# A change to a kernel

A Trainium2 kernel in raw Bass. Each change is traced through the code before it is run; then its result is given, and at the end why.

## The inputs

The reference program's inputs, by name, type and shape:

~~~text
x: float32 [8, 256, 256]
cond_64: float32 [8, 64]
fside_16xSxS_0: float32 [16, 256, 256]
mask_BxS_bk0: bool [8, 256]
L0_cond_wt: float32 [8, 256]
L0_cond_wg: float32 [8, 64]
L0_cond_w_gate: float32 [8, 256, 128]
L0_cond_w_up: float32 [8, 256, 128]
L0_cond_w_down: float32 [8, 128, 256]
L0_cond_sw_gate: float32 [256, 256]
L0_cond_sw_up: float32 [256, 256]
L0_cond_sw_down: float32 [256, 256]
L0_ffn_Wg: float32 [256, 8]
L0_ffn_bg: float32 [8]
L0_ffn_W1: float32 [8, 256, 512]
L0_ffn_b1: float32 [8, 512]
L0_ffn_W2: float32 [8, 512, 256]
L0_ffn_b2: float32 [8, 256]
L1_cond_g_in: float32 [256]
L1_cond_null_attn_bias: float32 [16]
L1_cond_Wq: float32 [256, 1024]
L1_cond_Wkv: float32 [256, 128]
L1_cond_Wo: float32 [1024, 256]
L1_cond_g_out: float32 [256]
L1_ffn_gate_w: float32 [16, 256]
L1_ffn_expert_bias: float32 [16]
L1_ffn_w1: float32 [16, 128, 256]
L1_ffn_b1: float32 [16, 128]
L1_ffn_w2: float32 [16, 256, 128]
L1_ffn_b2: float32 [16, 256]
L1_ffn_w3: float32 [16, 128, 256]
L1_ffn_b3: float32 [16, 128]
L1_ffn_sw1: float32 [256, 256]
L1_ffn_sb1: float32 [256]
L1_ffn_sw2: float32 [256, 256]
L1_ffn_sb2: float32 [256]
L1_ffn_sw3: float32 [256, 256]
L1_ffn_sb3: float32 [256]
~~~

## The kernel

This version passes the check below. Parts that the changes do not touch are left out, as marked.

~~~python
from contextlib import ExitStack
import concourse.bass as bass
from concourse import mybir
F32 = mybir.dt.float32
F16 = mybir.dt.float16
I32 = mybir.dt.int32
U32 = mybir.dt.uint32
U8 = mybir.dt.uint8
ALU = mybir.AluOpType
ACT = mybir.ActivationFunctionType
AX_X = mybir.AxisListType.X
P = 128
BATCH, SEQ, DIM = 8, 256, 256
TOKENS = BATCH * SEQ
TT = TOKENS // P
KD = DIM // P
PAIRS = 2 * TOKENS
RING = 4
ROWS = 8
PAIR = 2
DEEP = 3
ROWS_DEEP = 2 * PAIR * DEEP
HEADS, DH = 16, 64
# ... lines 24 to 30 left out
QUAD = 4
CHUNKS = 2
UNITS = CHUNKS * TT // QUAD
KEPT = 4
# ... lines 35 to 40 stand in the diff
    return not isinstance(s0, int) or 0 <= s0 + off < n
def wait(eng, sem, value):
    if not isinstance(value, int) or value > 0:
        eng.wait_ge(sem, value)
def steps(eng, n, body, lead, lag, first=RING, by=RING):
# ... lines 46 to 57 left out
    def __init__(self, sem, name, depth=RING, part_of=None):
# ... lines 59 to 67 left out
        self.before = list(ring.count)
# ... lines 69 to 71 left out
        self.after = list(ring.count)
class Stage:
    def __init__(self, sem, name, experts, src, loads, eps):
        self.name, self.E, self.NT, self.src, self.loads, self.eps = name, experts, slot_tiles(experts), src, loads, eps
        self.weights_loaded = sem(f"{name}_weights_loaded")
        self.tok_turned = sem(f"{name}_tok_turned")
        self.tokT_ready = sem(f"{name}_tokT_ready")
        self.logits_done = sem(f"{name}_logits_done")
        self.route_step = sem(f"{name}_route_step")
        self.exp_wanted = sem(f"{name}_exp_wanted")
        self.exp_done = sem(f"{name}_exp_done")
# ... lines 83 to 88 stand in the diff
        self.homed = sem(f"{name}_homed") if name == "d" else None
        self.routed = sem(f"{name}_routed")
        self.combined = sem(f"{name}_combined")
# ... lines 92 to 94 left out
        self.name, self.n, self.hw, self.hk, self.kind, self.st = name, n, hw, hk, kind, st
# ... lines 96 to 106 left out
class Shared:
    def __init__(self, sem, name, kept, per_quad, x_of, hT, parts, w_in, w_out, b_in):
# ... lines 109 to 111 left out
        self.part_ready = sem(f"{name}_part_ready")
        self.h_leaky = sem(f"{name}_h_leaky") if b_in is None else None
# ... lines 114 to 116 left out
    def parts_after(self, i):
        return 2 * min(i + 1, KEPT) + max(0, i + 1 - KEPT)
# ... lines 119 to 158 left out
def build(nc, io):
    ctx = ExitStack()
    with ctx:
        def sb(name, shape, dt=F32):
            return ctx.enter_context(nc.sbuf_tensor(name, shape, dt))
        def sem(name):
            return ctx.enter_context(nc.semaphore(name))
        def carve(region, sizes):
            at, parts = 0, []
# ... lines 168 to 181 left out
        a_xT = x2[:, :, :].rearrange("p t n -> p (t n)")
# ... lines 183 to 191 left out
        b_w1, b_w2, b_b1, b_b2 = carve(region_bd, [RING * 1024, 8192, 32, 2048])
        b_w1 = b_w1.rearrange("p (r n) -> p r n", r=RING)
        b_w2 = b_w2.rearrange("p (e k n) -> p e k n", e=8, k=4)
        b_b1 = b_b1.rearrange("p (e n) -> p e n", e=8)
        b_b2 = b_b2.rearrange("p (e n) -> p e n", e=8)
# ... lines 197 to 221 left out
        xT, hT = carve(inner, [DEEP * PAIR * DIM, RING * PAIR * P])
        logitsT = hT.rearrange("p (r n) -> p r n", r=2)
        xT = xT.rearrange("p (r i k n) -> p r i k n", r=DEEP, i=PAIR, k=KD)
        hT = hT.rearrange("p (r i n) -> p r i n", r=RING, i=PAIR)
        b_xT = b_xT.rearrange("p (r k n) -> p r k n", r=2, k=KD)
        b_hT = b_hT.rearrange("p (r n) -> p r n", r=RING)
# ... lines 228 to 233 stand in the diff
        ys = ys.rearrange("p (r n) -> p r n", r=RING)
        d_ys = gat.rearrange("p (r n) -> p r n", r=ROWS)
        gat = gat.rearrange("p (r c n) -> p r c n", r=RING, c=2)
# ... lines 237 to 267 left out
        ident = sb("ident", [P, P])
        before16 = sb("before16", [P, P], F16)
        ones16 = sb("ones16", [P, P], F16)
        iota_p16 = sb("iota_p16", [P, P], F16)
        iota_t = sb("iota_t", [P, 48])
        iota_128 = sb("iota_128", [P, 48])
        token_id1 = sb("token_id1", [P, 2, TT])
# ... lines 275 to 277 left out
        ones_f = sb("ones_f", [P, P])
        a_wt = sb("a_wt", [P, KD, 8])
        b_wg = sb("b_wg", [P, KD, 8])
        b_bg = sb("b_bg", [P, 8])
        d_gw = sb("d_gw", [P, KD, 16])
        d_eb = sb("d_eb", [P, 16])
        condT = sb("condT", [64, BATCH])
        a_wgT = sb("a_wgT", [64, 8])
        cg = sb("cg", [64, BATCH, 8])
        lg_g = sb("lg_g", [P, BATCH, 8])
        g_in = sb("g_in", [P, KD])
        d_sb2 = sb("d_sb2", [P, DIM])
        g_out = sb("g_out", [P, DIM])
        nvb = sb("nvb", [P, DH])
        nv2 = sb("nv2", [P, 1])
        nk2 = sb("nk2", [P, 1])
        nullb = sb("nullb", [P, HEADS])
        mask8 = sb("mask8", [P, BATCH, SEQ], U8)
# ... lines 296 to 305 left out
        psY = ctx.enter_context(nc.psum_tensor("psY", [P, 512], F32))
        psL = ctx.enter_context(nc.psum_tensor("psL", [P, 512], F32))
        psM = ctx.enter_context(nc.psum_tensor("psM", [P, 512], F32))
# ... lines 309 to 327 left out
        consts_made = sem("consts_made")
        first_loaded = sem("first_loaded")
        consts_loaded = sem("consts_loaded")
# ... lines 331 to 368 left out
        A = stage("a", 8, io["x"], 4, 1e-20)
        B = stage("b", 8, y0_dram, 3, 1e-9)
# ... lines 371 to 381 left out
        def shared(name, kept, per_quad, x_of, hT, parts, w_in, w_out, b_in):
# ... lines 383 to 385 left out
        a_xT = a_xT.rearrange("p (k t) -> p k t", k=KD)
# ... lines 387 to 391 left out
        A.shared = shared("as", A.tokT_ready, QUAD, a_x_of, a_hT, a_parts, a_sgu, a_sdown, None)
        B.shared = None
        D.shared = shared("ds", D.tokT_ready, QUAD // QT, d_x_of, d_hT, d_parts, d_s13, d_s2, d_sb13)
        B.token_ready, D.token_ready = A.combined, sem("d_token_ready")
        D.dispatched = Use(RingOf((rows_gathered_deep, ROWS, ROWS_DEEP)), 4 * BATCH)
        A.ffn, B.ffn, D.ffn = fA, fB, fD
# ... lines 398 to 405 left out
        class Experts:
# ... lines 407 to 409 left out
            def fetch(self, s0, o):
                if live(s0, o, self.f.n):
                    self.eng.reg_load(self.registers[o % self.depth], tile_expert[0:1, bass.ds(s0 + o, 1)])
            def of(self, o):
                return self.eng.snap(self.registers[o % self.depth], min_val=0, max_val=self.f.st.E - 1)
        def pe_turn_tokens(pe, st, rows, t, banks, u):
            wait(pe, st.tokT_ready, t - len(banks) + 1)
# ... lines 417 to 422 stand in the diff
                for t in range(QUAD * q, QUAD * q + QUAD):
# ... lines 424 to 441 stand in the diff
            pe.wait_ge(st.token_ready, t + 1)
            pe_turn_tokens(pe, st, xr[:, t % RING, :], t, router_x, t)
        def pe_router_logits(pe, st, w, t):
            pe.wait_ge(st.tokT_ready, t + 1)
            for k in range(KD):
# ... lines 447 to 455 stand in the diff
            oh_et = oh16[:, 0:n].rearrange("p (t e) -> p e t", e=st.E)
            pe.matmul(psM[:, 0:n], before16[:, :], oh_et, start=True, stop=True)
# ... lines 458 to 471 stand in the diff
            if 2 <= i < KEPT + 2:
                pe.wait_ge(sh.part_ready, sh.parts_after(i - 2))
            elif i >= KEPT + 2:
                pe.wait_ge(sh.h_ready, i - 1)
            for n, bank in enumerate((psH, psHT)):
                at = (n * CHUNKS + c) * P
                for k in range(KD):
                    last = pe.matmul(bank[:, c, :], sh.w_in[:, k, at:at + P], sh.x_of(k, q),
                                     start=(k == 0), stop=(k == KD - 1))
            last.then_inc(sh.h_mm, 1)
        def pe_shared_out(pe, sh, q):
            pe.wait_ge(sh.h_ready, CHUNKS * (q + 1))
            for i in range(QUAD):
                t = QUAD * q + i
# ... lines 486 to 489 left out
                last.then_inc(sh.y_mm, 1)
        def pe_route_and_shared(pe, st):
# ... lines 492 to 500 stand in the diff
                t = QUAD * q + i
                if t >= RING:
# ... lines 503 to 507 left out
        def pe_shared_rest_d(pe, sh):
            pe_shared_in(pe, sh, 4)
# ... lines 510 to 516 left out
        def pe_shared_rest_a(pe, sh):
            def turns(first, last):
                pe.wait_ge(sh.y_out, QUAD * turns_behind[first])
# ... lines 520 to 523 left out
            def out(q):
                wait(pe, B.tokT_ready, turned_before[q])
# ... lines 526 to 542 left out
        def act_shared_keep(act, sh, i):
            c = i % CHUNKS
            act.wait_ge(sh.h_mm, i + 1)
            for n, bank in enumerate((psH, psHT)):
                part = sh.parts[:, i, n, :]
                if sh.b_in is None:
                    nc.scalar.copy(part, bank[:, c, :]).then_inc(sh.part_ready, 1)
                else:
                    nc.scalar.activation(part, bank[:, c, :], ACT.Identity, bias=sh.b_in[:, n * CHUNKS + c:n * CHUNKS + c + 1]
                                         ).then_inc(sh.part_ready, 1)
# ... lines 553 to 582 left out
        def dve_shared_kept(dve, sh, i):
            q, c = i // CHUNKS, i % CHUNKS
            gate, up = sh.parts[:, i, 0, :], sh.parts[:, i, 1, :]
            dve.wait_ge(sh.part_ready, sh.gated_after(i))
# ... lines 587 to 591 left out
        def dve_shared_new(dve, sh, i):
            q, c = i // CHUNKS, i % CHUNKS
            gate, up, inner, own = psH[:, c, :], psHT[:, c, :], sh.hT[:, q % 2, c, :], sh.parts[:, i - KEPT, 0, :]
            dve.wait_ge(sh.y_mm, QUAD * (q - 1))
            if sh.b_in is None:
                dve.wait_ge(sh.h_ready, i - KEPT + 1)
                dve.wait_ge(sh.h_mm, i + 1)
                at = KEPT + 2 * (i - KEPT)
                nc.vector.tensor_scalar(own, gate, 0.01, None, ALU.mult).then_inc(sh.h_leaky, 1)
                dve.wait_ge(sh.h_leaky, at + 1)
                nc.vector.tensor_tensor(own, own, gate, ALU.max).then_inc(sh.h_leaky, 1)
                dve.wait_ge(sh.h_leaky, at + 2)
                nc.vector.tensor_tensor(inner, own, up, ALU.mult).then_inc(sh.h_ready, 1)
            else:
                dve.wait_ge(sh.part_ready, sh.gated_after(i))
                nc.vector.scalar_tensor_tensor(out=inner, in0=up, scalar=sh.b_in[:, CHUNKS + c:CHUNKS + c + 1], in1=own,
                                               op0=ALU.add, op1=ALU.mult).then_inc(sh.h_ready, 1)
        def pe_ffn_pairs(pe, f):
            experts = Experts(pe, f)
            def turn(p):
                wait(pe, f.xT_ready, p - DEEP + 1)
# ... lines 613 to 617 left out
            def products_in(p):
                pe.wait_ge(f.xT_ready, p + 1)
                wait(pe, f.h_ready, p - DEEP + 1)
# ... lines 621 to 627 left out
            def products_out(p):
# ... lines 629 to 633 left out
                last.then_inc(f.y_mm, 1)
                for t in f.tiles(p + 1):
                    experts.fetch(0, t)
# ... lines 637 to 642 stand in the diff
                if p + 1 < f.outs:
                    turn(p + 1)
                if p < f.outs:
# ... lines 646 to 683 left out
        def load_broadcast(eng, dst, name, s):
            ap = dst.rearrange("p a n -> p (a n)") if dst.ndim == 3 else dst
            eng.dma_start(ap, io[name].to_broadcast([P, io[name].shape[1]])).then_inc(s, 16)
        def act_router_quads(act, st):
            def logits(q):
                act.wait_ge(logitsT_done, q + 1)
                if q >= 2:
                    act.wait_ge(st.logits_done, QUAD * (q - 1))
                nc.scalar.copy(logitsT[0:st.E, q % 2, :], psH[0:st.E, q % 2, :]).then_inc(logitsT_ready, 1)
            for t in range(TT):
                act.wait_ge(st.tok_turned, t + 1)
# ... lines 695 to 701 stand in the diff
                for t in f.tiles(p):
                    experts.fetch(0, t)
            def place_w(p):
                wait(act, f.h_mm, p - DEEP + 1)
                for t in f.tiles(p):
                    nc.scalar.copy(f.w_ring[:, t % (DEEP * PAIR), :], f.w_of(experts.of(t))).then_inc(f.w_ready, 1)
            def copy_x(p):
                n = len(f.tiles(p))
                act.wait_ge(f.turned, p + 1)
                wait(act, f.h_mm, p - DEEP + 1)
                nc.scalar.copy(xT[:, p % DEEP, 0:n, :, :], pair_x[p % DEEP][:, 0:n, :, :]).then_inc(f.xT_ready, 1)
            def gate(p):
# ... lines 714 to 716 left out
                if f.kind == "leaky":
                    nc.scalar.mul(hT[:, p % RING, 0:n, :], pair_h[p % DEEP][:, 0:n, 0, :], 0.01).then_inc(f.h_pre, 1)
                else:
                    for t in f.tiles(p):
# ... lines 721 to 732 stand in the diff
            for p in range(f.outs):
                if p + 2 < f.outs:
                    copy_x(p + 2)
                fetch(p + 3)
# ... lines 737 to 739 left out
                if f.st is D and p in KEPT_AT:
                    act_shared_silu(act, D.shared, KEPT_AT.index(p))
# ... lines 742 to 788 left out
        def dve_ffn_pairs(dve, f):
# ... lines 790 to 805 left out
            def results(p):
                n, stored = len(f.tiles(p)), f.st.slots_stored
                dve.wait_ge(f.y_mm, p + 1)
                if f.st is D:
                    dst = d_ys[:, PAIR * (p % RING):PAIR * (p % RING) + n, :]
# ... lines 811 to 813 left out
                else:
                    dst = ys[:, PAIR * (p % 2):PAIR * (p % 2) + n, :]
                    if p >= 2:
                        wait_dma(dve, stored, 0, p - 2)
                if f.b_out is None:
                    nc.vector.tensor_copy(dst, pair_y[p % 2][:, 0:n, :]).then_inc(f.y_out, 1)
# ... lines 820 to 824 left out
            def fetch(p):
                if f.b_out is not None:
                    for t in f.tiles(p):
                        experts.fetch(0, t)
            def homes(p):
                for t in f.tiles(p):
                    dve.wait_ge(*rows_landed(f, 0, t))
                n, t, at = len(f.tiles(p)), PAIR * p, PAIR * p % ROWS
                ids = d_rows[:, at:at + n, DIM:DIM + 1].rearrange("p r o -> p (r o)")
                nc.vector.tensor_tensor(home_f[:, t:t + n], ids, inv_c[:, 0, t:t + n], ALU.mult).then_inc(D.homed, 1)
# ... lines 835 to 848 left out
        def dve_route(dve, st):
            E, NT, n = st.E, st.NT, TT * st.E
            count = [0]
            def done(ins):
                count[0] += 1
                ins.then_inc(st.route_step, 1)
                dve.wait_ge(st.route_step, count[0])
            def te(ap):
                return ap[:, 0:n].rearrange("p (t e) -> p t e", e=E)
            def et(ap):
                return ap[:, 0:n].rearrange("p (e t) -> p e t", e=E)
            def as_te(ap):
                return ap[:, 0:n].rearrange("p (e t) -> p t e", e=E)
            def per_token(ap):
                return ap.unsqueeze(2).to_broadcast([P, TT, E])
            v = nc.vector
            lg, key, tmp, oh1, oh2, sc = (te(a) for a in (rt_lg, rt_key, rt_tmp, rt_oh1, rt_oh2, rt_sc))
# ... lines 866 to 872 stand in the diff
            if st is A:
                lb = lg.rearrange("p (b i) e -> p b i e", i=QT)
                pb = psL[:, 0:n].rearrange("p (b i e) -> p b i e", i=QT, e=E)
                for i in range(QT):
                    done(v.tensor_tensor(lb[:, :, i, :], pb[:, :, i, :], lg_g[:, :, :], ALU.add))
            else:
                done(v.tensor_tensor(lg, lps, b_bg[:, :].unsqueeze(1).to_broadcast([P, TT, E]), ALU.add))
            key = lg
            rank = rank8[:, 16 - E:16].unsqueeze(1).to_broadcast([P, TT, E])
# ... lines 882 to 890 left out
            v.tensor_tensor(oh16[:, 0:n].rearrange("p (t e) -> p t e", e=E), oh1, oh2, ALU.add).then_inc(st.onehot_ready, 1)
# ... lines 892 to 903 left out
            done(v.tensor_tensor_scan(end_e, ones_f[:, 0:E], nt_e, 0.0, ALU.mult, ALU.add))
# ... lines 905 to 907 left out
            done(v.tensor_tensor(et(rt_pos), et(rt_pos), base_e.unsqueeze(2).to_broadcast([P, E, TT]), ALU.add))
            chosen = rt_tmp[:, 0:2 * n].rearrange("p (c t e) -> p c t e", c=2, e=E)
            done(v.tensor_tensor(chosen, rt_both[:, :, 0:n].rearrange("p c (t e) -> p c t e", e=E),
                                 as_te(rt_pos).unsqueeze(1).to_broadcast([P, 2, TT, E]), ALU.mult))
            done(v.tensor_reduce(slot_f, chosen.rearrange("p c t e -> p (c t) e"), AX_X, ALU.add))
            slot_i = slot_u[:, :]
# ... lines 914 to 927 stand in the diff
            both, ids, second = home_f[:, 0:NT], psL[:, 0:NT], psL[:, 64:64 + NT]
            if st is B:
                done(v.tensor_copy(both, ids))
                done(v.tensor_tensor(both, both, second, ALU.add))
                ids = both
            v.tensor_scalar(inv[:, 0:NT], ids, -1.0, 0.0, ALU.add, ALU.max).then_inc(st.routed, 1)
            spare = rt_pos[0:1, 0:NT]
            cmp = gat_flat[0:1, 0:NT * (E - 1)].rearrange("p (t e) -> p t e", e=E - 1)
            done(v.tensor_tensor(cmp, end_e[0:1, 0:E - 1].unsqueeze(1).to_broadcast([1, NT, E - 1]),
                                 iota_t[0:1, 0:NT].unsqueeze(2).to_broadcast([1, NT, E - 1]), ALU.is_le))
            done(v.tensor_reduce(spare, cmp, AX_X, ALU.add))
            v.tensor_copy(tile_expert[0:1, 0:NT], spare).then_inc(st.routed, 1)
# ... lines 940 to 959 left out
            dve.wait_ge(st.routed, st.all_routed)
        def act_route(act, st):
# ... lines 962 to 967 stand in the diff
                pool.wait_ge(st.routed, 1)
                if st is B:
                    wait_dmas(pool, st.token_stored)
            for t in range(first, last):
                if st is B and t >= ROWS:
                    pool.wait_ge(f.turned, t - ROWS + 1)
                elif st is A and t >= ROWS_DEEP:
                    pool.wait_ge(f.turned, (t - ROWS_DEEP) // PAIR + 1)
                landed, _ = rows_landed(f, 0, t)
# ... lines 977 to 992 left out
        def sp_load_rows(sp, st):
# ... lines 994 to 996 left out
            at = [sp.alloc_register(f"{f.name}_start{r}") for r in range(RING)]
# ... lines 998 to 1005 left out
        def sp_combine(sp, st):
            def load(t):
                sp.dma_start(gat[:, t % RING, :, :], pair_rows(st, t)).then_inc(st.gathered.sems[t % RING], 16)
            def store(t):
                sp.wait_ge(st.combined, t + 1)
                sp.dma_start(dram_tile(io["out"], t), xr[:, t % RING, :]).then_inc(out_stored.sems[t % RING], 16)
# ... lines 1012 to 1023 left out
        def pool_slots(pool, st, between=None):
# ... lines 1025 to 1045 left out
        def sp_store_slots(sp, st):
            f, tiles = st.ffn, by_tile(st.slot_dram).rearrange("t p d -> p t d")
            for p in range(f.outs):
                n, at = len(f.tiles(p)), PAIR * (p % 2)
# ... lines 1050 to 1076 left out
        def pe_scores(pe, p, j, b):
# ... lines 1078 to 1081 left out
            for i, (a, z) in enumerate(((0, KEYS0), (KEYS0, KEYS))):
                for o in range(2):
                    half = slice(DH * o, DH * o + DH)
# ... lines 1085 to 1094 left out
        def pe_sum(pe, p, j, b):
# ... lines 1096 to 1100 left out
            for n, keys, queries in ((0, 0, slice(0, SEQ)), (1, 1, slice(P, SEQ))):
                at = slice(n * SEQ, n * SEQ + queries.stop - queries.start)
# ... lines 1103 to 1152 left out
        def pe_z_counts(pe, b, bank):
# ... lines 1154 to 1165 left out
            last = pe.matmul(bank[:, 0:32].rearrange("p (i e) -> p i e", i=QT), ones16[:, :], earlier, start=False, stop=True,
                             skip_group_check=True)
# ... lines 1168 to 1178 left out
        def pe_dispatch_end(pe):
            sh = D.shared
            pe_z_logits(pe, BATCH - 2, psX)
            pe.wait_ge(D.weights_loaded, D.loads)
# ... lines 1183 to 1217 left out
                    pe_out(pe, p - 1, (j - 1) % NPAIR, b - (j == 0))
        def batches(eng, batch):
            for b in range(BATCH):
# ... lines 1221 to 1227 stand in the diff
            pe_queries(pe, 1, 1, 0, 0)
            pe_scores(pe, 0, 0, 0)
            batches(pe, pe_batch)
            pe_sum(pe, NPAIR * BATCH - 1, NPAIR - 1, BATCH - 1)
            pe_out(pe, NPAIR * BATCH - 1, NPAIR - 1, BATCH - 1)
        def act_rowsT(act, b, odd):
            act.wait_ge(C.xn_turned, b + 1)
            wait(act, C.kv_mm, b - 1)
            for k in range(KD):
                nc.scalar.activation(c_xnT[:, odd, k, :], rows_x[:, k, :, :].rearrange("p i n -> p (i n)"), ACT.Identity,
                                     scale=g_in[:, k:k + 1]).then_inc(C.xnT_ready, 1)
        def act_mask(act, b):
            wait(act, C.bm_ready, 16 * b)
            m = mask8[:, bass.ds(b, 1), :].rearrange("p o n -> p (o n)")
            for dst, src in ((c_mp[:, 1:KEYS0], m[:, 0:P]), (c_mp[:, KEYS0 + 1:KEYS], m)):
                nc.scalar.activation(dst, src, ACT.Copy, scale=-HIDDEN_KEY, bias=HIDDEN_KEY).then_inc(C.mask_ready, 1)
        def act_queries(act, k, j, new):
# ... lines 1245 to 1248 left out
            nc.scalar.mul(c_qr[:, j % 2, a:z], psY[:, a:z], -(float(DH) ** -0.5)).then_inc(C.qr_ready, 1)
        def act_exp(act, p, j, o):
            act.wait_ge(C.score_ready, 2 * p + o + 1)
            wait(act, C.p_turned, 2 * p + o - 1)
            for i, (a, z) in enumerate(((0, KEYS0), (KEYS0, KEYS))):
                nc.scalar.activation(c_p[:, o, a:z], c_sc[:, o, a:z], ACT.Exp, scale=-1.0,
                                     bias=c_min[:, o, i:i + 1], accum_out=c_sum[:, j % 2, o, i:i + 1]
# ... lines 1256 to 1260 left out
        def act_zT(act, b):
            act.wait_ge(D.tok_turned, b + 1)
            nc.scalar.copy(acc[:, QT * b:QT * b + QT, :].rearrange("p i n -> p (i n)"), psX[:, :]).then_inc(D.tokT_ready, 1)
# ... lines 1264 to 1273 left out
        def act_batch(act, b, odd, first, last):
            for j in range(NPAIR):
# ... lines 1276 to 1287 left out
                if j == 2 and b >= 2:
                    act_zT(act, b - 2)
# ... lines 1290 to 1296 stand in the diff
            act_queries(act, 1, 1, True)
            act_exp(act, 0, 0, 0)
# ... lines 1299 to 1389 left out
        def dve_key(dve, b, bank):
            dve.wait_ge(D.logits_done, b + 1)
            dve_settled(dve)
            logits = bank[:, 0:32].rearrange("p (i e) -> p i e", i=QT)
# ... lines 1394 to 1714 left out
        def pool_biases(pool, t):
# ... lines 1716 to 1718 left out
            if n in (0, 1):
                a = (0, KEYS0)[n]
                pool.tensor_copy(c_bias[:, :, a:a + 1].rearrange("p h o -> p (h o)"), nullb[:, :]).then_inc(C.bias_ready, 1)
# ... lines 1722 to 1748 left out
        def sp_load_d(sp):
            sp.wait_ge(fB.y_out, B.NT)
            for dst, name in ((d_w13, "d_w13"), (d_w2, "d_w2"), (d_s13, "d_s13"), (d_s2, "d_s2"), (d_sb13, "d_sb13"), (d_b13, "d_b13")):
                sp.dma_start(dst, io[name]).then_inc(D.weights_loaded, 16)
# ... lines 1753 to 1755 left out
            sp.dma_start(first_rows, stage_zero.unsqueeze(1).to_broadcast([P, 16, ZROW])).then_inc(D.weights_loaded, 16)
# ... lines 1757 to 1763 left out
        def weighted(st, c, u, t, dst, base):
            return nc.vector.scalar_tensor_tensor(out=dst, in0=gat[:, u, c, :], scalar=gates[:, c, t:t + 1], in1=base,
                                                  op0=ALU.mult, op1=ALU.add)
# ... lines 1767 to 1772 stand in the diff
        @block.sync
        def _(sp):
            x_tiles = io["x"].rearrange("(t p) d -> p t d", p=P)
# ... lines 1776 to 1785 stand in the diff
            sp_store_tokens(sp, A, store_y0)
            sp.wait_ge(fB.turned, RING)
            sp.dma_start(x2[:, :, :], x_tiles).then_inc(x_loaded, 16)
            for n, (dst, name) in enumerate(((c_wq, "c_wq"), (c_wkk, "c_wkk"), (c_wvv, "c_wvv"), (c_wo, "c_wo"))):
                sp.wait_ge(fB.turned, 2 * RING + 2 * n)
                sp.dma_start(dst, io[name]).then_inc(C.loaded, 16)
            bias = io["fside"].rearrange("h (i p) j -> i p h j", p=P)
            sp.dma_start(c_bias[:, :, 1:KEYS0], bias[0, :, :, 0:P]).then_inc(C.loaded, 16)
            sp.wait_ge(fB.turned, 4 * RING)
            sp.dma_start(c_bias[:, :, KEYS0 + 1:KEYS], bias[1]).then_inc(C.loaded, 16)
# ... lines 1796 to 1819 stand in the diff
            act_ffn_pairs(act, fD)
            act_shared_rest_d(act, D.shared)
        n_consts = 16 * (len(small) + len(spread))
        cond_step = sem("cond_step")
        @block.gpsimd
        def _(pool):
            pool.memset(ident[:, :], 0.0).then_inc(consts_made, 1)
            pool.memset(ones_f[:, :], 1.0).then_inc(consts_made, 1)
            pool.memset(minus_half[:, :], -0.5).then_inc(consts_made, 1)
            pool.memset(ones16[:, :], 1.0).then_inc(consts_made, 1)
            pool.memset(not_first[:, :, :], 1.0).then_inc(consts_made, 1)
            pool.iota(iota_p16[:, :], [[1, P]], base=0, channel_multiplier=0, allow_small_or_imprecise_dtypes=True).then_inc(consts_made, 1)
            pool.iota(iota_t[:, :], [[1, 48]], base=0, channel_multiplier=0, allow_small_or_imprecise_dtypes=True).then_inc(consts_made, 1)
            pool.iota(iota_128[:, :], [[P, 48]], base=0, channel_multiplier=0, allow_small_or_imprecise_dtypes=True).then_inc(consts_made, 1)
            pool.iota(token_id1[:, :, :], [[0, 2], [P, TT]], base=1, channel_multiplier=1, allow_small_or_imprecise_dtypes=True).then_inc(consts_made, 1)
            pool.iota(past_row[:, :], [[P, 48]], base=PAIRS + 1, channel_multiplier=1, allow_small_or_imprecise_dtypes=True).then_inc(consts_made, 1)
            pool.iota(rank8[:, :], [[-1, 16]], base=16, channel_multiplier=0, allow_small_or_imprecise_dtypes=True).then_inc(consts_made, 1)
            pool.iota(id_d[:, :, :], [[TOKENS, 2], [P, TT]], base=1, channel_multiplier=1, allow_small_or_imprecise_dtypes=True).then_inc(consts_made, 1)
            pool.iota(region_of[:, :], [[TOKENS, 16]], base=0, channel_multiplier=0, allow_small_or_imprecise_dtypes=True).then_inc(consts_made, 1)
            pool.iota(tile_col[:, 0:1], [[0, 1]], base=0, channel_multiplier=1, allow_small_or_imprecise_dtypes=True).then_inc(consts_made, 1)
            pool.iota(tile_col[:, 1:2], [[0, 1]], base=0, channel_multiplier=P, allow_small_or_imprecise_dtypes=True).then_inc(consts_made, 1)
            pool.memset(prev16[:, :], 0.0).then_inc(consts_made, 1)
            pool.wait_ge(consts_made, 16)
            pool.affine_select(out=ident[:, :], in_=ident[:, :], compare_op=ALU.not_equal, fill=1.0, base=0,
                               pattern=[[-1, P]], channel_multiplier=1).then_inc(consts_made, 1)
            pool.affine_select(out=before16[:, :], in_=ones16[:, :], compare_op=ALU.is_gt, fill=0.0, base=0,
                               pattern=[[1, P]], channel_multiplier=-1).then_inc(consts_made, 1)
            pool.memset(not_first[:, :, 0:1], 0.0).then_inc(consts_made, 1)
            pool_gather_rows(pool, A, 0, ROWS)
            pool_gather_rows(pool, A, ROWS, A.NT)
            pool_gather_results(pool, A)
            pool_gather_rows(pool, B, 0, ROWS)
            pool_slots(pool, B, pool_biases)
            pool_attention(pool)
            pool_scatter_results(pool, D)
# ... lines 1855 to 1876 stand in the diff
            pe.wait_ge(fA.y_out, fA.outs)
            pe_ffn_b(pe, fB)
            pe.wait_ge(fB.y_out, B.NT)
# ... lines 1880 to 1883 left out
            pe.wait_ge(D.shared.part_ready, D.shared.parts_after(KEPT - 1))
# ... lines 1885 to 1888 left out
        def _(dve):
            dve.wait_ge(first_loaded, 16 * len(first))
            for b in range(BATCH):
                last = nc.vector.tensor_scalar(cg[:, b, :], a_wgT[:, :], condT[:, b:b + 1], None, ALU.mult)
            last.then_inc(cond_step, 1)
            dve.wait_ge(cond_step, 2)
            nc.vector.tensor_copy(lg_g[:, :, :].rearrange("p b e -> p (b e)"), psM[:, 0:64]).then_inc(cond_step, 1)
            dve.wait_ge(cond_step, 3)
            dve.wait_ge(consts_made, n_made)
            dve_route(dve, A)
            dve_ffn_pairs(dve, fA)
            def combine_a(first, last):
                for t in range(first, last):
                    u = t % RING
                    wait_dma(dve, A.gathered, t - u, u)
                    dve.wait_ge(A.shared.y_out, t + 1)
                    wait(dve, B.tok_turned, t - RING + 1)
                    wait_slot_free(dve, B.token_stored, t - u, u)
                    weighted(A, 0, u, t, xr[:, u, :], acc[:, t, :]).then_inc(A.combine_step, 1)
                    dve.wait_ge(A.combine_step, t + 1)
                    weighted(A, 1, u, t, xr[:, u, :], xr[:, u, :]).then_inc(A.combined, 1)
# ... lines 1910 to 1919 left out
            dve.wait_ge(consts_loaded, n_consts)
# ... lines 1921 to 2019 left out
def kernel(**inputs):
# ... lines 2021 to 2024 left out
    arrays, io = {}, {}
    for name, a in layout(inputs).items():
        arrays[f"in_{name}"] = a
        io[name] = nc.dram_tensor(f"in_{name}", a.shape, mybir.dt.from_np(a.dtype), kind="ExternalInput").ap()
    io["out"] = nc.dram_tensor("out", (TOKENS, DIM), F32, kind="ExternalOutput").ap()
# ... lines 2030 to 2032 left out
~~~

## The check

Each version is built for the chip and then run in the instruction-level simulator with its race detector on. The run must end, and the outputs must be finite and agree with the reference within bounds. A version can fail by a data race, a semaphore race, a deadlock, NaN or inf, wrong values, a read of memory that it has not written, or a refusal by the build. The simulator fills memory that was never written with NaN and refuses most reads of bytes that still belong to an earlier tile.

## Change 1, to the kernel above

~~~diff
--- before.py
+++ after.py
@@ -35,6 +35,7 @@
 ZROW = DIM + 8
 KEPT_AT = (5, 7, 9, 11)
 EARLY = 8
+FIRST_ROWS = 16
 def slot_tiles(experts):
     return (PAIRS - experts) // P + experts
 def live(s0, off, n):
@@ -83,6 +84,9 @@
         self.onehot_ready = sem(f"{name}_onehot_ready")
         self.prefix_done = sem(f"{name}_prefix_done")
         self.eqrow_ready = sem(f"{name}_eqrow_ready") if name != "d" else None
+        self.rowf_ready = sem(f"{name}_rowf_ready") if name != "d" else None
+        self.eq_ready = sem(f"{name}_eq_ready") if name != "d" else None
+        self.eqrow_other = sem(f"{name}_eqrow_other") if name != "d" else None
         self.inv_done = sem(f"{name}_inv_done") if name != "d" else None
         self.psx_read = sem(f"{name}_psx_read") if name == "d" else None
         self.dest_ready = sem(f"{name}_dest_ready") if name == "d" else None
@@ -228,6 +232,7 @@
         xrT = xrT.rearrange("p (r k n) -> p r k n", r=2, k=KD)
         gat_flat = gat
         rt_lg, rt_key, rt_tmp, rt_oh1, rt_oh2, rt_sc, rt_pos, rt_small = carve(gat, [256] * 8)
+        row_f = rt_small[:, 160:192]
         rt_both = gat[:, 3 * 256:5 * 256].rearrange("p (c n) -> p c n", c=2)
         eq_tile = ys[:, 0:768].bitcast(F16)
         eq_row = work[:, 0:TT * P].bitcast(F16).rearrange("p (k n) -> p k n", k=2 * TT)
@@ -417,6 +422,14 @@
             for k in range(KD):
                 last = pe.transpose(banks[u % len(banks)][:, k, :], rows[:, k * P:(k + 1) * P], ident[:, :])
             last.then_inc(st.tok_turned, 1)
+        def pe_warm(pe):
+            pe.wait_ge(consts_made, 2)
+            for _ in range(8):
+                pe.matmul(psM[:, 0:P], ones_f[:, :], ones_f[:, :], start=True, stop=True)
+        def pe_cond_logits(pe):
+            pe.wait_ge(cond_step, 1)
+            pe.matmul(psM[:, 0:64], ones_f[0:64, :], cg[:, :, :].rearrange("p b e -> p (b e)"), start=True, stop=True
+                      ).then_inc(cond_step, 1)
         def pe_router_quads(pe, st, w):
             def turn_back(q):
                 pe.wait_ge(logitsT_ready, q + 1)
@@ -424,18 +437,30 @@
                     at = (t % QUAD) * P
                     pe.transpose(psL[:, t * st.E:(t + 1) * st.E], logitsT[0:st.E, q % 2, at:at + P], ident[0:st.E, 0:st.E]
                                  ).then_inc(st.logits_done, 1)
+            def direct(q):
+                for t in range(QUAD * q, QUAD * q + QUAD):
+                    pe.wait_ge(st.tokT_ready, t + 1)
+                    for k in range(KD):
+                        last = pe.matmul(psL[:, t * st.E:(t + 1) * st.E], a_xT[:, k, t * P:(t + 1) * P], w[:, k, :],
+                                         start=(k == 0), stop=(k == KD - 1))
+                    last.then_inc(st.logits_done, 1)
             quads = TT // QUAD
-            for q in range(quads + 2):
+            for q in range(quads + 1):
                 if q < quads:
                     pe.wait_ge(x_chunk.sems[q], 16)
                 for t in range(QUAD * q, min(QUAD * q + QUAD, TT)):
                     pe_turn_tokens(pe, st, acc[:, t, :], t, quad_x, t)
-                if 1 <= q <= quads:
+                if q == 1:
+                    pe.wait_ge(first_loaded, 16 * len(first))
+                    pe_cond_logits(pe)
+                if 1 <= q < quads:
                     pe.wait_ge(st.tokT_ready, QUAD * q)
                     for k in range(KD):
                         last = pe.matmul(psH[0:st.E, (q - 1) % 2, :], w[:, k, :],
                                          st.shared.x_of(k, q - 1), start=(k == 0), stop=(k == KD - 1))
                     last.then_inc(logitsT_done, 1)
+                if q == quads:
+                    direct(q - 1)
                 if q >= 2:
                     turn_back(q - 2)
         def pe_router_turn(pe, st, t):
@@ -447,9 +472,6 @@
                 last = pe.matmul(psL[:, t * st.E:(t + 1) * st.E], xrT[:, t % 2, k, :], w[:, k, :],
                                  start=(k == 0), stop=(k == KD - 1))
             last.then_inc(st.logits_done, 1)
-        def pe_keep_clock(pe, n):
-            for _ in range(n):
-                pe.transpose(psY[:, 0:P], ident[:, :], ident[:, :])
         def pe_counts(pe, st):
             n = TT * st.E
             pe.wait_ge(st.onehot_ready, 1)
@@ -458,14 +480,19 @@
             pe.matmul(psM[:, n:2 * n], ones16[:, :], oh_et, start=True, stop=True).then_inc(st.prefix_done, 1)
         def pe_invert(pe, st):
             eq = eq_tile[:, 0:2 * TT * st.NT].rearrange("p (k a) -> p k a", a=st.NT)
-            for k in range(2 * TT):
-                if k % QUAD == 0:
-                    pe.wait_ge(st.eqrow_ready, k // QUAD + 1)
-                at = 64 * (k // TT) if st is B else 0
-                last = pe.matmul(psL[:, at:at + st.NT], eq_row[:, k, :], eq[:, k, :], start=(k == 0), stop=(k % TT == TT - 1),
-                                 skip_group_check=True)
+            half = FIRST_ROWS // QUAD
+            for q in (0, 1, 4, 2, 5, 6, 3, 7):
+                if q < half:
+                    pe.wait_ge(st.eq_ready, 1)
+                    pe.wait_ge(st.eqrow_other, 2 * q + 2)
+                else:
+                    pe.wait_ge(st.eq_ready, 2)
+                    pe.wait_ge(st.eqrow_ready, q - half + 1)
+                for k in range(QUAD * q, QUAD * q + QUAD):
+                    at = 64 * (k // TT) if st is B else 0
+                    last = pe.matmul(psL[:, at:at + st.NT], eq_row[:, k, :], eq[:, k, :], start=(q == 0 and k == 0),
+                                     stop=k == 2 * TT - 1 or (st is B and k == TT - 1), skip_group_check=True)
             last.then_inc(st.inv_done, 1)
-            pe_keep_clock(pe, 28)
         def pe_shared_in(pe, sh, i):
             q, c = i // CHUNKS, i % CHUNKS
             pe.wait_ge(sh.kept, sh.per_quad * (q + 1))
@@ -492,9 +519,10 @@
             sh = st.shared
             pe_shared_in(pe, sh, 0)
             pe_counts(pe, st)
-            for i in range(1, KEPT):
-                pe_shared_in(pe, sh, i)
+            pe_shared_in(pe, sh, 1)
+            pe_shared_in(pe, sh, 2)
             pe_invert(pe, st)
+            pe_shared_in(pe, sh, 3)
         def pe_shared_last(pe, sh, q):
             pe.wait_ge(sh.h_ready, CHUNKS * (q + 1))
             for i in range(QUAD):
@@ -637,6 +665,8 @@
             for t in f.tiles(0):
                 experts.fetch(0, t)
             turn(0)
+            if f.st is A:
+                pe.wait_ge(A.shared.part_ready, A.shared.parts_after(KEPT - 1))
             products_in(0)
             turn(1)
             for p in range(1, f.outs + 2):
@@ -695,7 +725,6 @@
                 nc.scalar.copy(a_xT[:, :, t * P:(t + 1) * P], quad_x[t % QUAD]).then_inc(st.tokT_ready, 1)
                 if t >= QUAD and t % QUAD == QUAD - 1:
                     logits(t // QUAD - 1)
-            logits(TT // QUAD - 1)
         def act_ffn_pairs(act, f):
             experts = Experts(act, f, 2 * RING)
             def fetch(p):
@@ -721,12 +750,15 @@
                         nc.scalar.activation(hT[:, p % RING, t % PAIR, :], pair_h[p % DEEP][:, t % PAIR, 0, :], ACT.Silu,
                                              bias=f.b_in(0, experts.of(t))).then_inc(f.h_pre, 1)
             act.wait_ge(f.st.routed, f.st.tables)
-            for p in range(DEEP):
-                fetch(p)
+            fetch(0)
             if f.st is D:
                 wait_dmas(act, D.dispatched)
             place_w(0)
+            if f.st is A:
+                act_shared_keep(act, A.shared, KEPT - 1)
+            fetch(1)
             copy_x(0)
+            fetch(2)
             place_w(1)
             copy_x(1)
             place_w(2)
@@ -866,7 +898,6 @@
             best, w1, w2, den = (rt_small[:, i * TT:(i + 1) * TT] for i in range(4))
             c_e, nt_e, end_e, base_e = (rt_small[:, 64 + i * 16:64 + i * 16 + E] for i in range(4))
             half = rt_small[:, 128:160]
-            row_f = rt_small[:, 160:192]
             slot_f = rt_small[:, 192:224]
             dve.wait_ge(st.logits_done, TT)
             lps = psL[:, 0:n].rearrange("p (t e) -> p t e", e=E)
@@ -914,14 +945,18 @@
             done(v.tensor_copy(slot_i, slot_f))
             low = half.bitcast(I32)
             done(v.tensor_scalar(low, slot_i.bitcast(I32), P - 1, None, ALU.bitwise_and))
-            done(v.tensor_copy(row_f, low))
+            v.tensor_copy(row_f, low).then_inc(st.rowf_ready, 1)
+            dve.wait_ge(st.rowf_ready, 1)
             done(v.tensor_tensor(slot_f, slot_f, row_f, ALU.subtract))
             eq = eq_tile[:, 0:2 * TT * NT].rearrange("p (k a) -> p k a", a=NT)
-            done(v.tensor_tensor(eq, slot_f.unsqueeze(2).to_broadcast([P, 2 * TT, NT]),
-                                 iota_128[:, 0:NT].unsqueeze(1).to_broadcast([P, 2 * TT, NT]), ALU.is_equal))
-            done(v.tensor_tensor(eq, eq, token_id1[:, :, :].rearrange("p c t -> p (c t)").unsqueeze(2).to_broadcast([P, 2 * TT, NT]),
-                                 ALU.mult))
-            for k in range(0, 2 * TT, QUAD):
+            ids = token_id1[:, :, :].rearrange("p c t -> p (c t)")
+            for c in range(2):
+                ks = slice(c * TT, (c + 1) * TT)
+                done(v.tensor_tensor(eq[:, ks, :], slot_f[:, ks].unsqueeze(2).to_broadcast([P, TT, NT]),
+                                     iota_128[:, 0:NT].unsqueeze(1).to_broadcast([P, TT, NT]), ALU.is_equal))
+                v.tensor_tensor(eq[:, ks, :], eq[:, ks, :], ids[:, ks].unsqueeze(2).to_broadcast([P, TT, NT]), ALU.mult
+                                ).then_inc(st.eq_ready, 1)
+            for k in range(FIRST_ROWS, 2 * TT, QUAD):
                 v.tensor_tensor(eq_row[:, k:k + QUAD, :], row_f[:, k:k + QUAD].unsqueeze(2).to_broadcast([P, QUAD, P]),
                                 iota_p16[:, :].unsqueeze(1).to_broadcast([P, QUAD, P]), ALU.is_equal).then_inc(st.eqrow_ready, 1)
             dve.wait_ge(st.inv_done, 1)
@@ -962,6 +997,15 @@
             n = TT * st.E
             act.wait_ge(st.exp_wanted, 1)
             nc.scalar.activation(rt_sc[:, 0:n], rt_sc[:, 0:n], ACT.Exp, scale=0.5 if st is A else 0.2).then_inc(st.exp_done, 1)
+        def act_rows(act, st):
+            act.wait_ge(st.rowf_ready, 1)
+            for q in range(FIRST_ROWS // QUAD):
+                quad = eq_row[:, QUAD * q:QUAD * q + QUAD, :]
+                for k in range(QUAD * q, QUAD * q + QUAD):
+                    last = nc.scalar.activation(eq_row[:, k, :], iota_p16[:, :], ACT.Square, scale=-1.0, bias=row_f[:, k:k + 1])
+                last.then_inc(st.eqrow_other, 1)
+                act.wait_ge(st.eqrow_other, 2 * q + 1)
+                nc.scalar.activation(quad, quad, ACT.Relu, scale=-1.0, bias=1.0).then_inc(st.eqrow_other, 1)
         def pool_gather_rows(pool, st, first, last):
             f = st.ffn
             if first == 0:
@@ -1221,7 +1265,6 @@
                 batch(eng, b, b % 2, b == 0, b == BATCH - 1)
         def pe_attention(pe):
             pe_null(pe)
-            pe_keep_clock(pe, 64)
             pe_rows(pe, 0)
             pe_kv(pe, 0, 0)
             pe_queries(pe, 0, 0, 0, 0)
@@ -1290,7 +1333,6 @@
                 if j == 7 and last:
                     act_zT(act, b - 1)
         def act_attention(act):
-            nc.scalar.activation(a_wgT[:, :], a_wgT[:, :], ACT.Exp)
             act_rowsT(act, 0, 0)
             act_mask(act, 0)
             act_queries(act, 0, 0, True)
@@ -1767,6 +1809,9 @@
         block = ctx.enter_context(nc.Block())
         out_stored = Use(tokens_stored, TT)
         first = [(a_wt, "a_wt"), (condT, "condT"), (a_wgT, "a_wgT")]
+        small = [(b_wg, "b_wg"), (d_gw, "d_gw"), (g_in, "g_in"),
+                 (nv2, "nv2"), (nk2, "nk2")]
+        spread = [(b_bg, "b_bg"), (d_eb, "d_eb"), (g_out, "g_out"), (d_sb2, "d_sb2"), (nvb, "nvb"), (nullb, "nullb"), (mask8, "mask")]
         def load_all(eng, pairs, s):
             for dst, name in pairs:
                 eng.dma_start(dst[:], io[name]).then_inc(s, 16)
@@ -1776,10 +1821,14 @@
             for q in range(TT // QUAD):
                 sp.dma_start(acc[:, q * QUAD:(q + 1) * QUAD, :], x_tiles[:, q * QUAD:(q + 1) * QUAD, :]
                              ).then_inc(x_chunk.sems[q], 16)
-                if q == 0:
-                    load_all(sp, first, first_loaded)
             for dst, name in ((a_sgu, "a_sgu"), (a_sdown, "a_sdown"), (a_gu, "a_gu"), (a_down, "a_down")):
                 sp.dma_start(dst, io[name]).then_inc(A.weights_loaded, 16)
+            load_all(sp, small, consts_loaded)
+            for dst, name in spread:
+                load_broadcast(sp, dst[:], name, consts_loaded)
+            sp.dma_start(b_w2, io["b_w2"]).then_inc(B.weights_loaded, 16)
+            sp.dma_start(b_b1, io["b_b1"]).then_inc(B.weights_loaded, 16)
+            load_broadcast(sp, b_b2, "b_b2", B.weights_loaded)
             def store_y0(s0, u):
                 sp.dma_start(dram_tile(y0_dram, s0 + u), xr[:, u, :]).then_inc(B.token_stored.sems[u], 16)
             sp_store_slots(sp, A)
@@ -1796,24 +1845,19 @@
             sp_attention(sp)
             sp_load_rows(sp, D)
             sp_combine(sp, D)
-        small = [(b_wg, "b_wg"), (d_gw, "d_gw"), (g_in, "g_in"),
-                 (nv2, "nv2"), (nk2, "nk2")]
-        spread = [(b_bg, "b_bg"), (d_eb, "d_eb"), (g_out, "g_out"), (d_sb2, "d_sb2"), (nvb, "nvb"), (nullb, "nullb"), (mask8, "mask")]
         @block.scalar
         def _(act):
+            load_all(act, first, first_loaded)
             act_router_quads(act, A)
-            load_all(act, small, consts_loaded)
-            for dst, name in spread:
-                load_broadcast(act, dst[:], name, consts_loaded)
-            act.dma_start(b_w2, io["b_w2"]).then_inc(B.weights_loaded, 16)
-            act.dma_start(b_b1, io["b_b1"]).then_inc(B.weights_loaded, 16)
-            load_broadcast(act, b_b2, "b_b2", B.weights_loaded)
             act_route(act, A)
-            for i in range(KEPT):
-                act_shared_keep(act, A.shared, i)
+            act_shared_keep(act, A.shared, 0)
+            act_shared_keep(act, A.shared, 1)
+            act_rows(act, A)
+            act_shared_keep(act, A.shared, 2)
             act_ffn_pairs(act, fA)
             act_shared_rest_a(act, A.shared)
             act_route(act, B)
+            act_rows(act, B)
             act_ffn_b(act, fB)
             act_attention(act)
             act_dispatch_end(act)
@@ -1855,22 +1899,17 @@
         n_made = 19
         @block.tensor
         def _(pe):
+            pe_warm(pe)
             pe.wait_ge(consts_made, n_made)
-            pe.wait_ge(first_loaded, 16 * len(first))
             pe_router_quads(pe, A, a_wt)
-            pe.wait_ge(cond_step, 1)
-            pe.matmul(psM[:, 0:64], ones_f[0:64, :], cg[:, :, :].rearrange("p b e -> p (b e)"), start=True, stop=True
-                      ).then_inc(cond_step, 1)
             pe.wait_ge(A.weights_loaded, A.loads)
             pe_route_and_shared(pe, A)
             pe.wait_ge(A.routed, 2)
-            pe.wait_ge(A.shared.part_ready, A.shared.parts_after(KEPT - 1))
             pe_ffn_pairs(pe, fA)
             pe.wait_ge(fA.y_out, fA.outs)
             pe.wait_ge(consts_loaded, n_consts)
             pe_shared_rest_a(pe, A.shared)
             pe_counts(pe, B)
-            pe_keep_clock(pe, 56)
             pe_invert(pe, B)
             pe.wait_ge(B.weights_loaded, B.loads)
             pe.wait_ge(B.routed, 3)
~~~

### Trace

**Step 1. The hunks, in order.**
- `FIRST_ROWS = 16`. Semaphores `rowf_ready`, `eq_ready`, `eqrow_other` for stages a and b, six more in all.
- `row_f` becomes a build-level name for `rt_small[:, 160:192]`.
- `pe_warm` (psM 0:128, reads `ones_f`) and `pe_cond_logits` (psM 0:64) are new.
- `pe_router_quads`: one trip fewer, the last quad goes straight to psL, the cond matmul moves to q == 1.
- `pe_keep_clock` goes, with three calls.
- `pe_invert`: new order of quads and new waits.
- `pe_route_and_shared`: shared input 3 follows the inversion.
- `pe_ffn_pairs`: the part_ready wait moves behind `turn(0)`. `act_ffn_pairs`: fetches are spread, keep 3 moves in.
- `act_router_quads`: the last `logits` call goes.
- `dve_route`: half of `eq_row` moves to the new `act_rows`, and `eq` is made in two halves.
- The Exp on `a_wgT` goes. Loads move between the SP and ACT queues, and the main streams are reordered.

**Step 2. Semaphores and warm-up.** Does `pe.wait_ge(consts_made, 2)` cover `ones_f`? Pool issues `memset(ident)`, then `memset(ones_f)`, each adding 1. Every increment comes from one engine, and the Trainium skill's PSUM page calls the GpSimd queue strict FIFO, so value 2 is reached by the second instruction. The eight matmuls read initialised fp32 and write one bank. Nobody reads psM before `cond_step` reaches 2. The semaphore limit cannot be summed, since most declarations are left out.

**Step 3. The cond logits at q == 1.** DVE waits for first_loaded 48, writes `cg`, and adds 1 to `cond_step`. PE waits for 48 and for cond_step 1, then adds the second. DVE waits 2, copies psM, adds the third. ACT issues the three loads before anything else, so no cycle forms. `a_wt` is first read after the wait for 48. Could psM be one of the `quad_x` banks? Their definition is left out. psH and psHT carry 512 columns on each of two indices, two banks each; with psX, psY, psL, psM that makes eight. Two psHT banks, psX and psY would supply four, but the lines are unseen.

**Step 4. Router trips.** q=0 turns tokens 0–3. q=1 turns 4–7 and forms logits 0 in psH index 0. q=2 forms logits 1 and turns back quad 0. q=3 forms logits 2 in index 0; turn_back(0) already waited logitsT_ready 1, so ACT has read that index. q=4 runs `direct(3)` on tokens 12–15, each after tokT_ready t+1, then `turn_back(2)`. `logits_done` gets 4+4+4+4 = 16, which matches DVE's wait on TT. ACT calls logits 0, 1, 2 at t = 7, 11, 15; logits(2) wants logits_done 4, from turn_back(0) at q=2. ACT never waits for a fourth logitsT_done. A start matmul in psL clears bits of the bank, not data, and the transposes do not accumulate, so finished columns survive. Later `pe_shared_in(0)` overwrites psH index 0, and PE has by then waited logitsT_ready 3.

**Step 5. Is `row_f` safe to hand to ACT?** The carve gives `rt_small` 256 columns; `half` ends at 160 and `slot_f` starts at 192. DVE writes it with `.then_inc(st.rowf_ready, 1)`, and ACT waits 1. Later writers of those gat bytes follow DVE's `inv_done` wait, which follows PE's wait for eqrow_other 8, hence ACT's last read.

**Step 6. ACT's arithmetic.** Square of (row − iota) is at most 127² = 16129, finite in fp16; a match gives 0, any other at least 1. Relu(1 − v) then gives exactly 1 or 0. Quad q's squares end with increment 2q+1, ACT waits for it before the in-place Relu, and the Relu makes 2q+2. q=0 gives 1, 2; q=3 gives 7, 8. Bias is a [P,1] fp32 operand in one and the immediate 1.0 in the other; ACTIVATE takes both forms per the Trainium skill's ScalarE page. How the builder supplies 1.0 is not printed.

**Step 7. May ACT overwrite `work` at that time?** DVE used to write all of `eq_row` with only its own steps between the `row_f` copy and there. All cross-engine waits it had made come before rowf_ready, so ACT inherits them. ACT takes k 0–15, DVE takes 16–31, disjoint columns.

**Step 8. PE inversion.** Order 0,1,4,2,5,6,3,7. q=0 waits eq_ready 1 and eqrow_other 2; q=1 waits 4; q=4 waits eq_ready 2 and eqrow_ready 1; q=3 waits 8; q=7 waits eqrow_ready 4. DVE makes exactly four increments for k = 16, 20, 24, 28. For stage A one group starts at k=0 and stops at k=31, issued last. For B, k=16 writes columns 64 on after k=0 cleared the bank's bits, so it overwrites first and then adds; k=15 ends the first group in q=3. Each k appears once, and the sum does not depend on order.

**Step 9. Cycle between PE and ACT in stage A?** PE: in 0, counts, in 1, in 2 (part_ready 2), invert, in 3 (part_ready 4). ACT: route, keep 0 (h_mm 1), keep 1 (h_mm 2), rows, keep 2 (h_mm 3), then FFN. Keep 0 frees in 2. Rows needs only DVE, which needs prefix_done from counts. Invert needs rows. Everything moves.

**Step 10. FFN start.** ACT waits routed, fetches pair 0, places weights, keeps 3 (h_mm 4, made before PE reaches the FFN), then copy_x(0). PE does turn(0), waits part_ready 8, then products_in(0). Does `turn(0)` write a bank that keep 2 or 3 still reads? `pair_x` is left out. Keeps read psH and psHT; `pair_x[0]` in psX, psY, psL or psM would be clean, and the wait was placed exactly between turn and products. It stays unproven. Registers: pairs 0–2 use six of eight, each fetched before its place_w.

**Step 11. Load moves.** `small` and `spread` go to their own tensors, with the count unchanged. b_w2, b_b1, b_b2 go into `region_bd` now without ACT's router before them. Visible router data is in acc, x2, inner and psum; the region's other tenants are not printed. `small` is now defined before its first use, and n_consts still follows it. The dropped Exp only rewrote `a_wgT`, which no later printed line reads. No printed call of `pe_keep_clock` remains.

**Step 12. Weighing.** No printed line shows a fault. The riskiest new access is ACT's write and PE's read of `eq_row` 0–15, closed by `pe.wait_ge(st.eqrow_other, 2 * q + 2)`. The remaining doubt is a bank conflict at `turn(0)` or psM inside `quad_x`, both in unseen definitions. The forecast is that the version passes.

Verdict before the run: it passes the check (chance of passing: 80 in 100).

### Result

The version passed the check. It also gave the right result on a Trainium2 chip.

## Why change 1 passed

A near version produced NaN or inf:

~~~text
NonfiniteError: b_pairs has 32768 nan elements, 50%
~~~

From that version to this one:

~~~diff
--- before.py
+++ after.py
@@ -481,5 +481,5 @@
         def pe_invert(pe, st):
             eq = eq_tile[:, 0:2 * TT * st.NT].rearrange("p (k a) -> p k a", a=st.NT)
-            half, seen = FIRST_ROWS // QUAD, set()
+            half = FIRST_ROWS // QUAD
             for q in (0, 1, 4, 2, 5, 6, 3, 7):
                 if q < half:
@@ -491,7 +491,6 @@
                 for k in range(QUAD * q, QUAD * q + QUAD):
                     at = 64 * (k // TT) if st is B else 0
-                    last = pe.matmul(psL[:, at:at + st.NT], eq_row[:, k, :], eq[:, k, :], start=at not in seen,
+                    last = pe.matmul(psL[:, at:at + st.NT], eq_row[:, k, :], eq[:, k, :], start=(q == 0 and k == 0),
                                      stop=k == 2 * TT - 1 or (st is B and k == TT - 1), skip_group_check=True)
-                    seen.add(at)
             last.then_inc(st.inv_done, 1)
         def pe_shared_in(pe, sh, i):
~~~

The likeliest place to break is `pe_invert` for stage B, where two accumulation groups share the bank psL: columns from 0 for k 0–15, columns from 64 for k 16–31. The new order 0, 1, 4, 2, 5, 6, 3, 7 opens the second group while the first has only k 0–7.

`start=(q == 0 and k == 0)` clears the written-bits once. k=16 then finds its columns' bits clear and overwrites, while the first group's bits stay set, so k=8 adds. The rule is in the Trainium skill's PSUM page: a starting matmul clears the bits of its whole 2 KiB bank on the quadrants written, not only its own columns.

The near version's `start=at not in seen` started again at k=16. The first group's bits were cleared, k=8 overwrote its sum, and the ids of k 0–7 were lost. The message fits: 32768 = 128 × 256 is one choice of one token tile, half of a two-choice load of 65536. Likely the first-choice rows of an early tile were never written to `b_pairs` and read back as NaN. Stage A uses only `at = 0`, so it started once and was unharmed.

The kernel before the change ran k in order with `start=(k == 0)`, also one start. ACT's share of `eq_row` is ordered by the `eqrow_other` waits.

The trace in hindsight. The forecast was right. Step 8 decided it: one start at k=0, k=16 overwriting on clear bits, each k used once. It did not say what a second start would do to the open first group, though its facts imply it. Steps 3, 10 and 11 rested on left-out lines: the banks of `quad_x`, the banks of `pair_x`, and the other tenants of `region_bd`. Step 6 left open how the builder supplies `bias=1.0`. The simulator pass settles these for the checker: no conflict or race was reported there, and the build took the immediate. The chip run gave the right result, which shows no harm in that run without proving each ordering.

To carry over. When matmuls of two accumulation groups in one PSUM bank and the same quadrants are interleaved, check that no start flag falls while the other group is still open, even if the columns are disjoint.
